# A change to a kernel

A Trainium2 kernel in raw Bass. Each change is traced through the code before it is run; then its result is given, and at the end why.

## The inputs

From the reference program:

~~~python
kernel_name = 'mk_vit_tower_d2_tok_img768_r4_bd6747'
~~~

The reference program's inputs, by name, type and shape:

~~~text
x: float32 [16, 3, 96, 96]
L0_tok_ln_gamma: float32 [3840]
L0_tok_ln_beta: float32 [3840]
L0_tok_W: float32 [192, 3840]
L0_tok_b: float32 [192]
L0_attn_Wqkv: float32 [576, 192]
L0_attn_Wproj: float32 [192, 192]
L0_attn_bproj: float32 [192]
L0_attn_s_q: float32 []
L0_attn_s_k: float32 []
L0_attn_s_v: float32 []
L0_attn_s_attn: float32 []
L0_attn_s_after: float32 []
L0_ffn_router_w: float32 [192, 8]
L0_ffn_router_b: float32 [8]
L0_ffn_w1: float32 [8, 192, 512]
L0_ffn_w2: float32 [8, 192, 512]
L0_ffn_w3: float32 [8, 512, 192]
L1_attn_ln1_w: float32 [192]
L1_attn_ln1_b: float32 [192]
L1_attn_ln2_w: float32 [192]
L1_attn_ln2_b: float32 [192]
L1_attn_in_proj_w: float32 [902, 192]
L1_attn_conv_w: float32 [512, 4]
L1_attn_conv_b: float32 [512]
L1_attn_dt_bias: float32 [6]
L1_attn_A_log: float32 [6]
L1_attn_D_skip: float32 [6]
L1_attn_ssm_norm_w: float32 [384]
L1_attn_out_proj_w: float32 [192, 384]
L1_attn_fc1_w: float32 [768, 192]
L1_attn_fc2_w: float32 [192, 384]
L1_ffn_router_w: float32 [8, 192]
L1_ffn_Wg: float32 [8, 768, 192]
L1_ffn_Wu: float32 [8, 768, 192]
L1_ffn_Wd: float32 [8, 192, 768]
~~~

## The kernel

This version passes the check below. Parts that the changes do not touch are left out, as marked.

~~~python
from contextlib import ExitStack
import numpy as np
import concourse.bass as bass
from concourse import mybir
ALU = mybir.AluOpType
ACT = mybir.ActivationFunctionType
F32 = mybir.dt.float32
BF16 = mybir.dt.bfloat16
I32 = mybir.dt.int32
U32 = mybir.dt.uint32
AX = mybir.AxisListType
P = 128
IMGS, CH, SIDE, PATCH = 16, 3, 96, 16
GRID = SIDE // PATCH
NTOK = GRID * GRID
T = IMGS * NTOK
TT = (T + P - 1) // P
TPAD = TT * P
LAST = T - (TT - 1) * P
D, DH, DM = 192, 96, 2
HB = IMGS // 2 * NTOK
WIN = GRID + 1
NWIN = IMGS * WIN * WIN
NCH = CH * 2 * 4
NALL = NCH + CH * 2
RING = 12
KTOK = PATCH * PATCH * CH * 5
PAIRS = IMGS // 2
HEADS, HD = 12, 16
HH = HEADS // 2
QLO, QHI, AHI = -4.0, 3.0, 7.0
MAGIC = 12582912.0
EPS = 1e-5
E = 8
SSH, SSD, SSN = 6, 64, 64
DI = SSH * SSD
DC = 4
HP = DI // P
SEG = NTOK + DC - 1
M1_TILES = (T + E * (P - 1)) // P
M2_TILES = (2 * T + E * (P - 1)) // P
M1_H, M2_H = 512, 768
REM = D - P
DW = 2 * P
M1_BUFS, M2_BUFS = 8, 6
W_LOADS = 5
MAMBA_AT, ATTENTION_AT = 23 * 1024, 56 * 1024
WARM_START, WARM_SCORES, WARM_SORTED, WARM_NORM = 8, 12, (7, 7), 14
WEFF = (3, 6, 9, 12)
TILE_BANK = (4, 5, 6, 7, 1)
SUMS = 8
DX = D + 2
ORDER = (TT - 1,) + tuple(range(TT - 1))
N_CONST = 43
W2 = 2 * HH * NTOK
SEGW = SSH * NTOK
SPLITS = ((0, P, slice(REM, P)), (REM, D, slice(0, REM)))
Q_RUNS = ((0, 0, DH), (1, DH, 2 * DH), (0, 2 * DH, 3 * DH), (1, 3 * DH, 4 * DH))
V_RUNS = ((0, 2 * D, 3 * D),)
IN_RUNS = ((0, 0, 2 * P), (1, 2 * P, DI), (0, DI, DI + P), (1, DI + P, 2 * DI + P), (0, 2 * DI + P, 2 * DI + P + SSH))
FC_RUNS = ((0, 0, DI), (1, DI, 2 * DI))
RW_RUNS = ((0, 0, E),)
IN_PAIRS = ((2 * DI + P, 2 * DI), (DI, DI + P), (0, DI + 2 * P), (P, 2 * P))
# ... lines 64 to 78 left out
def build(nc, A, out):
    with ExitStack() as ctx:
        def sb(name, shape, dt=F32, scope=ctx):
            return scope.enter_context(nc.sbuf_tensor(name, shape, dt))
        ps = ctx.enter_context(nc.psum_tensor("ps", [P, 8, 512], F32))
        def row_of(b, n, parts=P):
            return ps[0:parts, b:b + n, :].rearrange("p b n -> p (b n)")
        def two_halves(b, parts=P):
            return ps[0:parts, b:b + 2, 0:HB]
        def scratch(name, rows, cols, dt):
            return nc.dram_tensor(name, (rows, cols), dt, kind="Internal").ap()
# ... lines 90 to 106 left out
        root = sb("root", [P, 1])
        magic_t = sb("magic_t", [P, 1])
        neg_magic = sb("neg_magic", [P, 1])
        neg_r = sb("neg_r", [P, P])
        tile_m = sb("tile_m", [P, M2_TILES])
        spare = sb("spare", [P, 2, M2_TILES])
        token_val = sb("token_val", [P, 2, TT, 4], BF16)
        minus = sb("minus", [P, E - 1])
        busy = sb("busy", [P, 512], BF16)
        wqkv = sb("wqkv", [P, 2, 3 * D])
# ... lines 117 to 137 left out
        xn = sb("xn", [P, TT, D])
# ... lines 139 to 159 left out
        slotf = sb("slotf", [P, 2, TT])
        slot_m = sb("slot_m", [P, 2, TT])
        slot_r = sb("slot_r", [P, 2, TT])
        inv = sb("inv", [P, 4, M2_TILES])
        row_f = sb("row_f", [P, 2, M2_TILES])
        src_id = sb("src_id", [P, M2_TILES], I32)
        row_id = sb("row_id", [P, M2_TILES], I32)
        teb = sb("teb", [1, M2_TILES - E, E - 1])
# ... lines 168 to 171 left out
        def weight_buffers(m, n, hid):
            arena = ExitStack()
            bufs = [(sb(f"wup{m}_{b}", [P, 3 * hid], scope=arena),
                     sb(f"wdn{m}_{b}", [P, hid // P, D], scope=arena)) for b in range(n)]
            arena.close()
            return bufs
        wbuf = [weight_buffers(0, M1_BUFS, M1_H), weight_buffers(1, M2_BUFS, M2_H)]
        arena = ExitStack()
# ... lines 180 to 199 left out
        arena = ExitStack()
# ... lines 201 to 218 left out
        arena = ExitStack()
        sb("below_routing", [P, M2_BUFS * (3 * M2_H + M2_H // P * D)], scope=arena)
        at_r = sb("at_r", [P, 2 * TT, P], BF16, scope=arena)
        at_n = sb("at_n", [P, 2 * TT, M2_TILES], BF16, scope=arena)
        val_n = sb("val_n", [P, 2 * TT, 4, M2_TILES], BF16, scope=arena)
        sg = sb("sg", [P, 2, M2_H // 2], scope=arena)
        ht = sb("ht", [P, 2, 2, M2_H // 2], scope=arena)
        ysb = [sb("ysb0", [P, 2, D], BF16, scope=arena), sb("ysb1", [P, 2, D], scope=arena)]
        yg = [sb("yg0", [P, 1, TT, D], BF16, scope=arena), sb("yg1", [P, 2, TT, D], scope=arena)]
        xg = sb("xg", [P, M2_TILES, DW], scope=arena)
        xgt = sb("xgt", [P, 2, M2_TILES * P], scope=arena)
        arena.close()
        arena = ExitStack()
        sb("below_mamba", [P, MAMBA_AT // 4], scope=arena)
        xpad = sb("xpad", [P, HP + 1, IMGS, SEG], scope=arena)
# ... lines 234 to 253 left out
        S = {n: ctx.enter_context(nc.semaphore(n)) for n in """
# ... lines 255 to 257 left out
            g_const g_pad g_sq a_beta g_wout g_hb g_ssm
            v_c v_rp v_rs v_top a_s1 a_pstd a_cv a_dtr a_ssr v_wug v_weff v_acc v_h v_bn v_mv v_xn v_xt v_qe v_ki v_vi v_pre v_clip v_oi v_ot
            v_var v_lg v_oh v_te v_gt v_ht v_cv v_u v_one g_mix a_root v_id v_src v_inv v_la g_av v_gm v_mix v_dtx v_ys v_yz
            v_x2 v_fc v_cs
            a_sq a_xp a_s12 a_std a_xt a_qf a_vf a_at a_of a_ot a_ex a_gt a_sg a_y a_cp a_z a_xs a_dt
            a_dec a_ysq a_fc
            p_ch p_st p_ht p_tr p_qk p_v p_sc p_av p_otr p_proj p_lg p_rk p_inv p_gt p_gu p_y p_in p_dt p_g
            p_seg p_xs p_ys p_ssq p_out p_fc p_f2""".split()}
        d_y = (S["d_ya"], S["d_yb"])
        MOE = (dict(n=M1_TILES, hid=M1_H, k=1, w12=A["m1_w12"], w3=A["m1_w3"], before=0, bufs=M1_BUFS),
               dict(n=M2_TILES, hid=M2_H, k=2, w12=A["m2_w12"], w3=A["m2_w3"], before=M1_TILES, bufs=M2_BUFS))
        for r in MOE:
            r["groups"] = [(0, 1), (1, 2)] + [(i, i + 2) for i in range(2, r["n"], 2)]
            r["group_of"] = [i for i, (lo, hi) in enumerate(r["groups"]) for _ in range(lo, hi)]
        GROUPS = [0, len(MOE[0]["groups"])]
        def weight_uses(m, j):
            b = j % MOE[m]["bufs"]
            uses = j // MOE[m]["bufs"] + 1
            if m == 1:
                uses += len(range(b, M1_TILES, M1_BUFS))
            return b, uses
        def rows_gathered(m, i):
            lo, hi = MOE[m]["groups"][i]
            rows = hi - lo
            if m == 1 and i < len(MOE[0]["groups"]):
                lo, hi = MOE[0]["groups"][i]
                rows += hi - lo
            return 16 * rows
        N_ATT, N_SSM, N_FIRST = 16 * 26, 16 * 40, 14
# ... lines 287 to 289 left out
            def load(dst, src, s):
                sp.dma_start(dst, src).then_inc(S[s], 16)
# ... lines 292 to 302 left out
            def rows_of(dst, name, lo, hi, cols, at, s):
                src = A[name]
                while lo < hi:
                    m, p = divmod(lo, DH)
                    n = min(hi - lo, DH - p)
                    load(dst[at:at + n, cols[0]:cols[1]], src[p:p + n, m, cols[2]:cols[3]], s)
                    lo, at = lo + n, at + n
            def split(dst, name, runs, s, shift=0):
                for v, c0, c1 in runs:
                    lo, hi, part = SPLITS[v]
                    cols = (c0 - shift, c1 - shift, c0, c1)
                    rows_of(dst[:, 0], name, lo, hi, cols, 0, s)
                    rows_of(dst[:, 1], name, (hi, 0)[v], (D, lo)[v], cols, part.start, s)
# ... lines 316 to 351 left out
            def token_rows(m):
                sp.wait_ge(S["v_xn"], TT * (2 if m == 0 else 6))
                rows = token_x[m].rearrange("(t p) d -> p t d", p=P)
                load(rows[:, :, 0:D], xn[:], "d_tx")
                load(rows[:, :, D:DW], xn[:, :, P:D], "d_tx")
            def later_experts(m, first):
                r = MOE[m]
                for j in range(first, r["n"]):
                    if j == E:
                        sp.wait_ge(S["v_te"], m + 1)
                    sp.wait_ge(S["p_y"], j - r["bufs"] + 1 + r["before"])
                    if j < E:
                        expert_weights(m, j)
                    else:
                        expert_weights(m, j, sp.value_load(te[0:1, j - E:j - E + 1], min_val=0, max_val=E - 1))
            def results(m):
                r = MOE[m]
                for b in range(2):
                    sp.wait_ge(d_y[b], 8 * (r["n"] + r["before"]))
                for k in range(r["k"]):
                    y = token_y[m][k * TPAD:(k + 1) * TPAD, :].rearrange("(t p) d -> p t d", p=P)
                    s = ("d_yg", "d_yg2")[k]
                    load(yg[m][:, k, 0:TT - 1, :], y[:, 0:TT - 1], s)
                    load(yg[m][0:LAST, k, TT - 1, :], y[0:LAST, TT - 1], s)
# ... lines 376 to 402 left out
        def _(pool):
            g = nc.gpsimd
            made = [0]
            def const(ins):
                made[0] += 1
                ins.then_inc(S["g_const"], 1)
                pool.wait_ge(S["g_const"], made[0])
# ... lines 410 to 425 left out
            assert made[0] == N_FIRST
            g.memset(xt[:, :, T:TPAD], 0.0).then_inc(S["g_pad"], 1)
            g.memset(xtp[:, :, :, NTOK:64], 0.0).then_inc(S["g_pad"], 1)
            n_sq = [0]
            def step(ins):
                n_sq[0] += 1
                ins.then_inc(S["g_sq"], 1)
                pool.wait_ge(S["g_sq"], n_sq[0])
# ... lines 434 to 464 left out
            const(g.iota(iota_t[:], pattern=[[1, M2_TILES - E], [-1, E - 1]], base=E - 2, channel_multiplier=0,
                         allow_small_or_imprecise_dtypes=True))
            def iota(out, pattern, base=0, channel_multiplier=0):
                const(g.iota(out, pattern=pattern, base=base, channel_multiplier=channel_multiplier,
                             allow_small_or_imprecise_dtypes=True))
            iota(neg_r[:], [[-1, P]])
            const(g.tensor_scalar(neg_r[:], neg_r[:], 1.0 / P, None, ALU.mult))
            iota(tile_m[:], [[1, M2_TILES]])
            const(g.tensor_scalar(tile_m[:], tile_m[:], MAGIC, None, ALU.add))
            for m in range(2):
                iota(spare[:, m], [[P, M2_TILES]], base=(m + 1) * TPAD, channel_multiplier=1)
            tv = token_val[:].rearrange("p k t c -> p c k t")
            iota(tv[:, 0], [[0, 2], [0, TT]], channel_multiplier=1)
            iota(tv[:, 1], [[0, 2], [1, TT]])
            iota(tv[:, 2], [[1, 2], [0, TT]])
            const(g.memset(tv[:, 3], 1.0))
            assert made[0] == N_CONST
            pool.wait_ge(S["v_h"], TT)
            g.memset(ki[:, :, :, NTOK:64], 0.0).then_inc(S["g_pad"], 1)
            g.memset(vi[:], 0.0).then_inc(S["g_pad"], 1)
            g.memset(at[:, :, W2:512], 0.0).then_inc(S["g_pad"], 1)
            g.memset(ot[:, :, T:TPAD], 0.0).then_inc(S["g_pad"], 1)
            pool.wait_ge(S["d_att"], N_ATT)
            g.tensor_tensor(hb[:], h[:], bproj[:].unsqueeze(1).broadcast_to([P, TT, D]), ALU.add)\
# ... lines 489 to 492 left out
            def experts_io(m):
                r = MOE[m]
                n, before = r["n"], r["before"]
                pool.wait_ge(S["v_src"], m + 1)
                pool.wait_ge(S["d_tx"], 32 * (m + 1))
                for j in range(n):
                    g.indirect_dma_start(
                        xg[:, j, :], None, token_x[m],
                        bass.IndirectOffsetOnAxis(ap=src_id[:, j:j + 1], axis=0))\
                        .then_inc(S[f"d_xg{r['group_of'][j]}"], 16)
                pool.wait_ge(S["v_id"], m + 1)
                for j in range(n):
                    pool.wait_ge(S["a_y"], j + 1 + before)
                    g.indirect_dma_start(
                        token_y[m], bass.IndirectOffsetOnAxis(ap=row_id[:, j:j + 1], axis=0),
                        ysb[m][:, j % 2, :], None).then_inc(d_y[j % 2], 16)
            experts_io(0)
            pool.wait_ge(S["v_h"], 3 * TT)
            g.memset(xpad[:, :, :, 0:DC - 1], 0.0).then_inc(S["g_ssm"], 1)
            g.memset(xst[:, :, :, NTOK:64], 0.0).then_inc(S["g_ssm"], 1)
            g.memset(bt[:, :, NTOK:64], 0.0).then_inc(S["g_ssm"], 1)
            g.memset(yt[:, :, T:TPAD], 0.0).then_inc(S["g_ssm"], 1)
            g.memset(dtr[:, :, NTOK:64], 0.0).then_inc(S["g_ssm"], 1)
            g.memset(ssr[:, T:TPAD], 0.0).then_inc(S["g_ssm"], 1)
            pool.wait_ge(S["v_la"], 1)
            g.tensor_tensor(av[:].rearrange("p j h n -> p (j h) n"),
# ... lines 519 to 523 left out
            for j in range(1, PAIRS, 2):
                pool.wait_ge(S["a_dec"], j // 2 + 1)
                g.tensor_tensor(mix[:, j], dec[:, j].unsqueeze(2).broadcast_to([P, SSH, 2, NTOK]),
                                gm[:, j].unsqueeze(1).broadcast_to([P, SSH, 2, NTOK]), ALU.mult)\
                    .then_inc(S["g_mix"], 1)
            pool.wait_ge(S["v_x2"], TT)
            g.tensor_tensor(hb[:], h[:], x2[:], ALU.add).then_inc(S["g_hb"], 1)
            experts_io(1)
        @block.scalar
        def _(act):
            a = nc.scalar
            for c in range(CH):
                act.wait_ge(S[f"d_x{c}"], 16)
                for k in range(8):
# ... lines 538 to 550 left out
                    act.wait_ge(S["d_gam"], 32)
                    act.wait_ge(S["v_weff"], WEFF[n // 4 if n < 8 else c + 1] - 2)
                    a.activation(wall[:, n, :], wall[:, n, :], ACT.Copy, scale=bet[:, n:n + 1])\
                        .then_inc(S["a_beta"], 1)
# ... lines 555 to 568 left out
            def deviations(i, twice=False):
                for t in range(TT):
                    act.wait_ge(S["v_mv"], TT * (i - 1) + t + 1)
                    a.activation(std[:, t:t + 1], mv[:, t, 1:2], ACT.Sqrt,
                                 bias=eps2_t[:] if twice else eps_t[:], scale=1.0 + EPS if twice else 1.0)\
                        .then_inc(S["a_std"], 1)
            def transposed(i, padded=False, ln=None):
                act.wait_ge(S["p_tr"], 2 * i - 1)
                act.wait_ge(S["g_pad"], 2)
# ... lines 578 to 582 left out
                if ln is None:
                    a.copy(dst, src).then_inc(S["a_xt"], 1)
                else:
                    act.wait_ge(S["d_ssm"], N_SSM)
                    a.activation(dst, src, ACT.Identity, bias=ln[:, 1, 0:1],
                                 scale=ln[:, 0, 0:1]).then_inc(S["a_xt"], 1)
            transposed(1, padded=True)
            act.wait_ge(S["v_cs"], 3)
            for r in range(4):
                if r == 2:
# ... lines 593 to 614 left out
            def experts(m):
# ... lines 616 to 621 left out
                a.activation(ex8[:, :, s], below[:, :, s], ACT.Exp).then_inc(S["a_ex"], 1)
                def gathered(i):
                    lo, hi = r["groups"][i]
                    act.wait_ge(S["p_gt"], 2 * (GROUPS[m] + i) + 1)
                    a.copy(xgt[:, 0, lo * P:hi * P], ps[:, 6, 0:(hi - lo) * P]).then_inc(S["a_gt"], 1)
                def silu(j, s):
                    act.wait_ge(S["p_gu"], j * 2 + (s + 1 + 2 * before))
                    a.activation(sg[:, s, 0:half], ps[:, 2 * s, 0:half], ACT.Silu).then_inc(S["a_sg"], 1)
                def result(j):
                    act.wait_ge(S["p_y"], j + (1 + before))
                    if j >= 2:
                        act.wait_ge(d_y[j % 2], j // 2 * 16 + 8 * before)
                    a.copy(ysb[m][:, j % 2, :], ps[:, 4 + j % 2, 0:D]).then_inc(S["a_y"], 1)
                gathered(0)
                for j in range(n):
                    if j == 0:
                        gathered(1)
# ... lines 639 to 680 left out
            for q in range(4):
                act.wait_ge(S["p_seg"], q + 1)
                a.activation(dec[:, 2 * q:2 * q + 2].rearrange("p j h n -> p (j h n)"),
                             ps[:, q, 0:2 * SEGW], ACT.Exp).then_inc(S["a_dec"], 1)
            for r in range(HP):
                act.wait_ge(S["v_yz"], r + 1)
                a.activation(ysq[:, r, 0:T], yt[:, r, 0:T], ACT.Square).then_inc(S["a_ysq"], 1)
            a.activation(root[:], eps_t[:], ACT.Sqrt).then_inc(S["a_root"], 1)
            act.wait_ge(S["p_ssq"], 1)
            a.copy(ssr[:, 0:T].rearrange("p (b n) -> p b n", b=2), two_halves(6, 1)).then_inc(S["a_ssr"], 1)
            act.wait_ge(S["p_ssq"], 2)
            a.activation(std2[:], ps[:, 3, 0:TT], ACT.Sqrt, bias=eps_t[:], scale=1.0 / DI)\
# ... lines 693 to 701 left out
        def _(dve):
            v = nc.vector
            chain = [0]
            def link(ins):
                chain[0] += 1
                ins.then_inc(S["v_c"], 1)
                dve.wait_ge(S["v_c"], chain[0])
# ... lines 709 to 750 left out
            def moments(i, t):
                dve.wait_ge(S["p_ht"], i + 1)
                if i == 0:
                    dve.wait_ge(S["a_s1"], 1)
                link(v.tensor_scalar(negmu[:, t:t + 1], ps[:, TILE_BANK[t], D:D + 1], -1.0 / KTOK, None, ALU.mult))
                link(v.scalar_tensor_tensor(out=var[:, t:t + 1], in0=negmu[:, t:t + 1], scalar=negmu[:, t:t + 1],
                                            in1=mom[:, t:t + 1], op0=ALU.mult, op1=ALU.subtract))
                v.tensor_scalar(nvar[:, t:t + 1], var[:, t:t + 1], 0.0, None, ALU.min).then_inc(S["v_var"], 1)
# ... lines 759 to 772 left out
            def normalised_first(i, t):
                dve.wait_ge(S["a_std"], i + 1)
                v.reciprocal(rstd[:, t:t + 1], std[:, t:t + 1]).then_inc(S["v_rs"], 1)
                dve.wait_ge(S["v_rs"], i + 1)
                v.tensor_scalar(xn[:, t, :], h[:, t, :], mv[:, t, 0:1], rstd[:, t:t + 1],
                                ALU.subtract, ALU.mult).then_inc(S["v_xn"], 1)
            def statistics(i, t, src, between=None):
                v.bn_stats(st6[:, t, :], src[:, t, :]).then_inc(S["v_bn"], 1)
                if between is not None:
                    between()
                dve.wait_ge(S["v_bn"], TT * (i - 1) + t + 1)
                v.bn_aggr(mv[:, t, :], st6[:, t, :]).then_inc(S["v_mv"], 1)
            def layer_norm(i, tile, src, ready, base, stds, dst=xn):
                n_r = TT * (i - 1)
                def reciprocal(t):
                    dve.wait_ge(S["a_std"], stds + t + 1)
                    v.reciprocal(rstd[:, t:t + 1], std[:, t:t + 1]).then_inc(S["v_rs"], 1)
                def normalised(t):
                    dve.wait_ge(S["v_rs"], n_r + t + 1)
                    v.tensor_scalar(dst[:, t, :], src[:, t, :], mv[:, t, 0:1], rstd[:, t:t + 1],
                                    ALU.subtract, ALU.mult).then_inc(S["v_xn"], 1)
# ... lines 794 to 828 left out
            v.tensor_tensor(c_sc[:, 1:2], c_sc[:, 3:4], rsc[:, 4:5], ALU.mult).then_inc(S["v_cs"], 1)
# ... lines 830 to 858 left out
            for q in range(4):
                dve.wait_ge(S["a_of"], q + 1)
                j2 = slice(2 * q, 2 * q + 2)
                link(v.tensor_scalar(oc[:, j2], of[:, j2], MAGIC, QLO, ALU.subtract, ALU.max))
                v.tensor_scalar(oi[:, j2], oc[:, j2], QHI, None, ALU.min).then_inc(S["v_oi"], 1)
            dve.wait_ge(S["p_otr"], 2)
            v.tensor_copy(ot[:, 1, 0:T].rearrange("p (b n) -> p b n", n=NTOK),
# ... lines 866 to 868 left out
            def attended(t):
                dve.wait_ge(S["p_proj"], t + 1)
                v.scalar_tensor_tensor(out=h[:, t, :], in0=ps[:, TILE_BANK[t], 0:D], scalar=scales[:, 4:5],
                                       in1=hb[:, t, :], op0=ALU.mult, op1=ALU.add).then_inc(S["v_h"], 1)
            def experts(m, tile):
# ... lines 874 to 896 left out
                if K == 1:
                    v.tensor_copy(ohb[:], oh[:, 0]).then_inc(S["v_oh"], 1)
                    v.tensor_tensor(below[:], logit[:], top8[:, :, 0:1].broadcast_to([P, TT, E]),
                                    ALU.subtract).then_inc(S["v_lg"], 1)
                else:
                    v.tensor_tensor(ohb[:], oh[:, 0], oh[:, 1], ALU.add).then_inc(S["v_oh"], 1)
                    v.tensor_tensor(below[:, :, 0:1], top8[:, :, 1:2], top8[:, :, 0:1],
                                    ALU.subtract).then_inc(S["v_lg"], 1)
                dve.wait_ge(S["p_rk"], m + 1)
                ranks = ps[:, 7, 0:TT * E].rearrange("p (t e) -> p t e", e=E)
# ... lines 907 to 918 left out
                link(v.tensor_tensor(pick[:, 0:K], rank_b[:].unsqueeze(1).broadcast_to([P, K, TT, E]),
                                     oh[:, 0:K], ALU.mult))
                link(v.tensor_reduce(slotf[:, 0:K], pick[:, 0:K], AX.X, ALU.add))
                link(v.tensor_scalar(slot_m[:, 0:K], slotf[:, 0:K], -(P - 1) / (2 * P), MAGIC, ALU.add, ALU.add))
                link(v.scalar_tensor_tensor(out=slot_r[:, 0:K], in0=slot_m[:, 0:K], scalar=MAGIC,
                                            in1=slotf[:, 0:K], op0=ALU.subtract, op1=ALU.subtract))
                kt = K * TT
                link(v.tensor_tensor(at_n[:, 0:kt, 0:n], slot_m[:, 0:K].rearrange("p k t -> p (k t)").unsqueeze(2)
                                     .broadcast_to([P, kt, n]),
                                     tile_m[:, 0:n].unsqueeze(1).broadcast_to([P, kt, n]), ALU.is_equal))
                link(v.tensor_tensor(val_n[:, 0:kt, :, 0:n], at_n[:, 0:kt, 0:n].unsqueeze(2)
                                     .broadcast_to([P, kt, 4, n]),
                                     token_val[:, 0:K].rearrange("p k t c -> p (k t) c").unsqueeze(3)
                                     .broadcast_to([P, kt, 4, n]), ALU.mult))
                v.tensor_tensor(at_r[:, 0:kt, :], slot_r[:, 0:K].rearrange("p k t -> p (k t)").unsqueeze(2)
                                .broadcast_to([P, kt, P]),
                                neg_r[:].unsqueeze(1).broadcast_to([P, kt, P]), ALU.is_equal)\
                    .then_inc(S["v_inv"], 1)
                dve.wait_ge(S["p_inv"], m + 1)
                link(v.tensor_copy(inv[:, :, 0:n], ps[:, 5, 0:4 * n].rearrange("p (c n) -> p c n", n=n)))
                v.scalar_tensor_tensor(out=src_id[:, 0:n], in0=inv[:, 1, 0:n], scalar=float(P),
                                       in1=inv[:, 0, 0:n], op0=ALU.mult, op1=ALU.add).then_inc(S["v_src"], 1)
                dve.wait_ge(S["a_ex"], m + 1)
                if K == 1:
                    link(v.tensor_reduce(gsum[:], ex8[:], AX.X, ALU.add))
                    link(v.reciprocal(gate[:, 0], gsum[:]))
                else:
                    link(v.tensor_scalar(gsum[:], ex8[:, :, 0], 1.0, None, ALU.add))
                    link(v.reciprocal(gate[:, 0], gsum[:]))
                    link(v.tensor_tensor(gate[:, 1], gate[:, 0], ex8[:, :, 0], ALU.mult))
                link(v.scalar_tensor_tensor(out=row_f[:, 0, 0:n], in0=inv[:, 2, 0:n], scalar=float(TPAD),
                                            in1=inv[:, 0, 0:n], op0=ALU.mult, op1=ALU.add))
                link(v.scalar_tensor_tensor(out=row_f[:, 0, 0:n], in0=inv[:, 1, 0:n], scalar=float(P),
                                            in1=row_f[:, 0, 0:n], op0=ALU.mult, op1=ALU.add))
                link(v.tensor_scalar(row_f[:, 1, 0:n], inv[:, 3, 0:n], -1.0, 1.0, ALU.mult, ALU.add))
                link(v.tensor_tensor(row_f[:, 1, 0:n], row_f[:, 1, 0:n], spare[:, m, 0:n], ALU.mult))
                v.tensor_tensor(row_id[:, 0:n], row_f[:, 0, 0:n], row_f[:, 1, 0:n], ALU.add)\
                    .then_inc(S["v_id"], 1)
                link(v.tensor_tensor(teb[:, 0:n - E, :], base_e[0:1, 1:E].unsqueeze(1).broadcast_to([1, n - E, E - 1]),
                                     iota_t[:, 0:n - E, :], ALU.is_le))
                link(v.tensor_reduce(tef[:, 0:n - E], teb[:, 0:n - E, :], AX.X, ALU.add))
                v.tensor_scalar(te[:, 0:n - E], tef[:, 0:n - E], float(E - 1), None, ALU.min).then_inc(S["v_te"], 1)
                def gathered(i):
                    lo, hi = r["groups"][i]
                    dve.wait_ge(S["p_gt"], 2 * (GROUPS[m] + i) + 2)
                    v.tensor_copy(xgt[:, 1, lo * P:hi * P], ps[:, 7, 0:(hi - lo) * P])\
                        .then_inc(S["v_gt"], 1)
                def product(j, s):
                    dve.wait_ge(S["a_sg"], j * 2 + (s + 1 + 2 * before))
                    v.tensor_tensor(ht[:, j % 2, s, 0:half], sg[:, s, 0:half], ps[:, 2 * s + 1, 0:half], ALU.mult)\
                        .then_inc(S["v_ht"], 1)
                gathered(0)
                for j in range(n):
                    if j == 0:
                        gathered(1)
# ... lines 974 to 977 left out
            def routed(t):
                rows = P if t < TT - 1 else LAST
                dve.wait_ge(S["d_yg"], 32)
                v.scalar_tensor_tensor(out=h[0:rows, t, :], in0=yg[0][0:rows, 0, t, :],
                                       scalar=gate[0:rows, 0, t:t + 1], in1=h[0:rows, t, :],
                                       op0=ALU.mult, op1=ALU.add).then_inc(S["v_h"], 1)
# ... lines 984 to 987 left out
            for t in range(TT):
                v.tensor_scalar(xn[:, t, :], h[:, t, :], mv[:, t, 0:1], rstd2[:, t:t + 1],
                                ALU.subtract, ALU.mult).then_inc(S["v_xn"], 1)
            transposed(3, padded=True, ln=ln1)
            v.tensor_scalar(nega[:, 2], alog[:], 88.7, None, ALU.min).then_inc(S["v_u"], 1)
            dve.wait_ge(S["p_dt"], 2)
            link(v.tensor_tensor(dtw[:, 0], ps[:, 4, 0:PAIRS * SSH].rearrange("p (j h) -> p j h", h=SSH),
# ... lines 995 to 999 left out
            dve.wait_ge(S["a_dt"], 2)
            v.tensor_scalar(dtw[:, 3], dtw[:, 2], 1.0, None, ALU.add).then_inc(S["v_one"], 1)
            dve.wait_ge(S["v_one"], 1)
            link(v.reciprocal(dtw[:, 5], dtw[:, 3]))
# ... lines 1004 to 1060 left out
            def scanned(t):
                dve.wait_ge(S["p_out"], t + 1)
                v.scalar_tensor_tensor(out=x2[:, t, :], in0=ps[:, TILE_BANK[t], 0:D],
                                       scalar=rstd2[:, t:t + 1], in1=xn[:, t, :], op0=ALU.mult, op1=ALU.add)\
                    .then_inc(S["v_x2"], 1)
# ... lines 1066 to 1073 left out
            def fed_forward(t):
                dve.wait_ge(S["p_f2"], t + 1)
                v.tensor_tensor(h[:, t, :], ps[:, TILE_BANK[t], 0:D], hb[:, t, :], ALU.add)\
                    .then_inc(S["v_h"], 1)
# ... lines 1078 to 1088 left out
        def _(pe):
            mm = nc.tensor.matmul
            def keep_busy(bank, n):
                for _ in range(n):
                    mm(ps[:, bank, :], busy[:, 0:P], busy[:], start=True, stop=True)
            pe.wait_ge(S["g_const"], N_FIRST)
            keep_busy(0, WARM_START)
            def chunk(n, t):
                return mm(ps[:, TILE_BANK[t], 0:D + 1], xp[:, n % RING, t * P:t * P + P], weff[:, n, 0:D + 1],
                          start=(n == 0), stop=(n == NCH - 1))
# ... lines 1099 to 1139 left out
            def windows(m, b, rows=slice(0, P)):
                return xtp[rows, m, 8 * b:8 * b + 8, 0:NTOK]
            def paired(outs, w, cols, moving):
                for v in range(2):
                    c0, c1 = cols[v]
                    for b in range(2):
                        mm(outs[v][b], w[:, 0, c0:c1], moving(v, b), start=True, stop=False)
                for b in range(2):
                    done = []
                    for v in range(2):
                        c0, c1 = cols[v]
                        rows = SPLITS[v][2]
                        done.append(mm(outs[v][b], w[rows, 1, c0:c1], moving(1 - v, b, rows), start=False, stop=True))
                return done
# ... lines 1154 to 1190 left out
            def attend(j):
                if j == 0:
                    pe.wait_ge(S["v_vi"], 2)
                pe.wait_ge(S["a_at"], j + 1)
                for i in range(2):
                    for hh in range(HEADS):
                        ins = mm(ps[64 * i:64 * i + 64, j // 2, (j % 2) * D + hh * HD:(j % 2) * D + (hh + 1) * HD],
                                 at[:, j % 2, hh * NTOK:hh * NTOK + 64], vi[:, i, j, hh * HD:(hh + 1) * HD],
                                 start=True, stop=True)
                ins.then_inc(S["p_av"], 1)
# ... lines 1201 to 1223 left out
            def experts(m_):
# ... lines 1225 to 1233 left out
                ins.then_inc(S["p_lg"], 1)
                pe.wait_ge(S["v_oh"], m_ + 1)
                for t in range(TT):
                    for u in range(t):
# ... lines 1238 to 1241 left out
                    ins = mm(ps[:, 7, TT * E:TT * E + E], onesb[0:k, :], ohb[0:k, t, :], start=(t == 0),
                             stop=(t == TT - 1))
                ins.then_inc(S["p_rk"], 1)
                pe.wait_ge(S["v_inv"], m_ + 1)
                for i in range(r["k"] * TT):
                    k = P if i % TT < TT - 1 else LAST
                    ins = mm(ps[:, 5, 0:4 * n], at_r[0:k, i, :],
                             val_n[0:k, i, :, 0:n], start=(i == 0), stop=(i == r["k"] * TT - 1))
                ins.then_inc(S["p_inv"], 1)
                def gathered(i):
                    lo, hi = r["groups"][i]
                    pe.wait_ge(S[f"d_xg{i}"], rows_gathered(m_, i))
                    if i >= 1:
                        pe.wait_ge(S["a_gt"], GROUPS[m_] + i)
                        pe.wait_ge(S["v_gt"], GROUPS[m_] + i)
                    for m in range(2):
                        for c in range(hi - lo):
                            ins = nc.tensor.transpose(ps[:, 6 + m, c * P:c * P + P],
                                                      xg[:, lo + c, m * P:m * P + P], ident[:])
                        ins.then_inc(S["p_gt"], 1)
                pe.wait_ge(S["v_src"], m_ + 1)
                keep_busy(0, WARM_SORTED[m_])
                gathered(0)
                def up_main(j, s):
                    up, _ = wbuf[m_][j % r["bufs"]]
                    if s == 0:
                        b, uses = weight_uses(m_, j)
                        pe.wait_ge(S[f"d_wb{b}"], 16 * W_LOADS * uses)
                        pe.wait_ge(S["a_gt"], GROUPS[m_] + r["group_of"][j] + 1)
                        pe.wait_ge(S["v_gt"], GROUPS[m_] + r["group_of"][j] + 1)
                    if j >= 1:
                        pe.wait_ge(S["v_ht"], 2 * (j - 1 + before) + s + 1)
                    for g in range(2):
                        for c in range(tiles):
                            col = g * hid + (s * tiles + c) * P
                            mm(ps[:, 2 * s + g, c * P:c * P + P], up[:, col:col + P],
                               xgt[:, 0, j * P:j * P + P], start=(c == 0), stop=False)
                def up_rest(j, s):
                    up, _ = wbuf[m_][j % r["bufs"]]
                    for c in range(tiles):
                        col = 2 * hid + (s * tiles + c) * P
                        for g in range(2):
                            rows = slice(REM * g, REM * g + REM)
                            ins = mm(ps[:, 2 * s + g, c * P:c * P + P], up[rows, col:col + P],
                                     xgt[rows, 1, j * P:j * P + P], start=False, stop=(c == tiles - 1))
                    ins.then_inc(S["p_gu"], 1)
                def down(j):
                    _, dn = wbuf[m_][j % r["bufs"]]
                    pe.wait_ge(S["v_ht"], 2 * (j + before) + 2)
                    if j >= 2:
                        pe.wait_ge(S["a_y"], j + (before - 1))
                    for c in range(2 * tiles):
                        ins = mm(ps[:, 4 + j % 2, 0:D], ht[:, j % 2, c // tiles, c % tiles * P:c % tiles * P + P],
                                 dn[:, c, :], start=(c == 0), stop=(c == 2 * tiles - 1))
                    ins.then_inc(S["p_y"], 1)
# ... lines 1297 to 1312 left out
            for i, pair in enumerate(IN_PAIRS):
# ... lines 1314 to 1331 left out
                else:
                    done[0].then_inc(S["p_dt" if i == 0 else "p_in"], 1)
                    done[1].then_inc(S["p_in"], 1)
            pe.wait_ge(S["g_av"], 1)
# ... lines 1336 to 1349 left out
            def token_major(j):
                if j == 1:
                    pe.wait_ge(S["v_gm"], 1)
                if j >= 2:
                    pe.wait_ge(S["v_dtx"], j - 1)
                for r in range(HP):
                    ins = nc.tensor.transpose(ps[:, 6 + j % 2, r * P:r * P + P],
                                              xst[:, r, 2 * j:2 * j + 2, :].rearrange("p i n -> p (i n)"),
                                              ident[:])
                ins.then_inc(S["p_xs"], 1)
# ... lines 1360 to 1400 left out
            def halves(m, b, rows=slice(0, P)):
                return xt[rows, m, HB * b:HB * b + HB]
# ... lines 1403 to 1415 left out
def _halves(w):
    return w.reshape(DM, DH, -1).transpose(1, 0, 2)
def _chunks(w):
    return w.reshape(-1, P, w.shape[-1]).transpose(1, 0, 2)
def _patch_rows(w):
    n = w.shape[0]
    w = w.reshape(n, 2, 8, 2, 8, 5, CH)
    sh = np.stack([w[..., s, :] for s in (1, 3, 4, 2)])
    sh = sh.transpose(4, 3, 5, 6, 2, 0, 1)
    sh = sh.reshape(P, NCH, n)
    un = w[..., 0, :]
    un = un[:, ::-1, :, ::-1]
    un = un.transpose(3, 2, 4, 5, 1, 0).reshape(P, CH * 2, n)
    return sh, un
def _rows(w):
    return np.broadcast_to(w.reshape(1, -1), (P, w.size))
def kernel(**inputs):
# ... lines 1433 to 1456 left out
    L = "L1_attn_"
# ... lines 1458 to 1471 left out
    for name, arr in a.items():
        arrays["in_" + name] = np.ascontiguousarray(arr)
        aps[name] = nc.dram_tensor("in_" + name, arr.shape, mybir.dt.from_np(arr.dtype),
                                   kind="ExternalInput").ap()
    out = nc.dram_tensor("out_h", (T, D), F32, kind="ExternalOutput").ap()
# ... lines 1477 to 1480 left out
~~~

## The check

Each version is built for the chip and then run in the instruction-level simulator with its race detector on. The run must end, and the outputs must be finite and agree with the reference within bounds. A version can fail by a data race, a semaphore race, a deadlock, NaN or inf, wrong values, a read of memory that it has not written, or a refusal by the build. The simulator fills memory that was never written with NaN and refuses most reads of bytes that still belong to an earlier tile. The race detector takes semaphore waits and drains, with what follows from them, as order. Queue order serves between TensorE's matmuls and transposes, except in the row-tile case below; on another engine it does not order a compute instruction's write after an earlier compute instruction's read, whatever the distance. It also counts as data races, when nothing orders them, two engines on one PSUM bank and 32-partition quadrant, reads included; two matmuls from different row tiles of one tiling mode into one bank and quadrant; and two Pool instructions in which different Q7 cores both read or both write the same 16 partitions, the cores being counted from each operand's start partition. A wait on an engine's compute instruction covers its earlier compute instructions. Most reads of SBUF or PSUM bytes last written under another tensor's name are refused, padding included.

## Change 1, to the kernel above

~~~diff
--- before.py
+++ after.py
@@ -45,7 +45,7 @@
 M1_BUFS, M2_BUFS = 8, 6
 W_LOADS = 5
 MAMBA_AT, ATTENTION_AT = 23 * 1024, 56 * 1024
-WARM_START, WARM_SCORES, WARM_SORTED, WARM_NORM = 8, 12, (7, 7), 14
+WARM_START, WARM_SCORES, WARM_SORTED, WARM_NORM = 8, 12, (5, 5), 14
 WEFF = (3, 6, 9, 12)
 TILE_BANK = (4, 5, 6, 7, 1)
 SUMS = 8
@@ -107,10 +107,11 @@
         root = sb("root", [P, 1])
         magic_t = sb("magic_t", [P, 1])
         neg_magic = sb("neg_magic", [P, 1])
-        neg_r = sb("neg_r", [P, P])
+        neg_r = sb("neg_r", [P, P], BF16)
+        pos_r = sb("pos_r", [P, P], BF16)
         tile_m = sb("tile_m", [P, M2_TILES])
-        spare = sb("spare", [P, 2, M2_TILES])
-        token_val = sb("token_val", [P, 2, TT, 4], BF16)
+        less_spare = sb("less_spare", [P, 2, M2_TILES])
+        token_val = sb("token_val", [P, 2, TT, 3], BF16)
         minus = sb("minus", [P, E - 1])
         busy = sb("busy", [P, 512], BF16)
         wqkv = sb("wqkv", [P, 2, 3 * D])
@@ -160,8 +161,7 @@
         slotf = sb("slotf", [P, 2, TT])
         slot_m = sb("slot_m", [P, 2, TT])
         slot_r = sb("slot_r", [P, 2, TT])
-        inv = sb("inv", [P, 4, M2_TILES])
-        row_f = sb("row_f", [P, 2, M2_TILES])
+        unused = sb("unused", [P, M2_TILES])
         src_id = sb("src_id", [P, M2_TILES], I32)
         row_id = sb("row_id", [P, M2_TILES], I32)
         teb = sb("teb", [1, M2_TILES - E, E - 1])
@@ -220,13 +220,14 @@
         sb("below_routing", [P, M2_BUFS * (3 * M2_H + M2_H // P * D)], scope=arena)
         at_r = sb("at_r", [P, 2 * TT, P], BF16, scope=arena)
         at_n = sb("at_n", [P, 2 * TT, M2_TILES], BF16, scope=arena)
-        val_n = sb("val_n", [P, 2 * TT, 4, M2_TILES], BF16, scope=arena)
+        val_n = sb("val_n", [P, 2 * TT, 3, M2_TILES], BF16, scope=arena)
         sg = sb("sg", [P, 2, M2_H // 2], scope=arena)
         ht = sb("ht", [P, 2, 2, M2_H // 2], scope=arena)
         ysb = [sb("ysb0", [P, 2, D], BF16, scope=arena), sb("ysb1", [P, 2, D], scope=arena)]
         yg = [sb("yg0", [P, 1, TT, D], BF16, scope=arena), sb("yg1", [P, 2, TT, D], scope=arena)]
         xg = sb("xg", [P, M2_TILES, DW], scope=arena)
         xgt = sb("xgt", [P, 2, M2_TILES * P], scope=arena)
+        one_first = sb("one_first", [P, TT, P], scope=arena)
         arena.close()
         arena = ExitStack()
         sb("below_mamba", [P, MAMBA_AT // 4], scope=arena)
@@ -258,9 +259,9 @@
             g_const g_pad g_sq a_beta g_wout g_hb g_ssm
             v_c v_rp v_rs v_top a_s1 a_pstd a_cv a_dtr a_ssr v_wug v_weff v_acc v_h v_bn v_mv v_xn v_xt v_qe v_ki v_vi v_pre v_clip v_oi v_ot
             v_var v_lg v_oh v_te v_gt v_ht v_cv v_u v_one g_mix a_root v_id v_src v_inv v_la g_av v_gm v_mix v_dtx v_ys v_yz
-            v_x2 v_fc v_cs
+            v_x2 v_fc v_cs v_f0 v_first v_val
             a_sq a_xp a_s12 a_std a_xt a_qf a_vf a_at a_of a_ot a_ex a_gt a_sg a_y a_cp a_z a_xs a_dt
-            a_dec a_ysq a_fc
+            a_dec a_ysq a_fc a_f1
             p_ch p_st p_ht p_tr p_qk p_v p_sc p_av p_otr p_proj p_lg p_rk p_inv p_gt p_gu p_y p_in p_dt p_g
             p_seg p_xs p_ys p_ssq p_out p_fc p_f2""".split()}
         d_y = (S["d_ya"], S["d_yb"])
@@ -270,6 +271,7 @@
             r["groups"] = [(0, 1), (1, 2)] + [(i, i + 2) for i in range(2, r["n"], 2)]
             r["group_of"] = [i for i, (lo, hi) in enumerate(r["groups"]) for _ in range(lo, hi)]
         GROUPS = [0, len(MOE[0]["groups"])]
+        RESTS = [0, len(MOE[0]["groups"]) - 1]
         def weight_uses(m, j):
             b = j % MOE[m]["bufs"]
             uses = j // MOE[m]["bufs"] + 1
@@ -469,15 +471,15 @@
                              allow_small_or_imprecise_dtypes=True))
             iota(neg_r[:], [[-1, P]])
             const(g.tensor_scalar(neg_r[:], neg_r[:], 1.0 / P, None, ALU.mult))
+            const(g.tensor_scalar(pos_r[:], neg_r[:], -1.0, None, ALU.mult))
             iota(tile_m[:], [[1, M2_TILES]])
             const(g.tensor_scalar(tile_m[:], tile_m[:], MAGIC, None, ALU.add))
             for m in range(2):
-                iota(spare[:, m], [[P, M2_TILES]], base=(m + 1) * TPAD, channel_multiplier=1)
+                iota(less_spare[:, m], [[-P, M2_TILES]], base=-(m + 1) * TPAD, channel_multiplier=-1)
             tv = token_val[:].rearrange("p k t c -> p c k t")
             iota(tv[:, 0], [[0, 2], [0, TT]], channel_multiplier=1)
-            iota(tv[:, 1], [[0, 2], [1, TT]])
-            iota(tv[:, 2], [[1, 2], [0, TT]])
-            const(g.memset(tv[:, 3], 1.0))
+            iota(tv[:, 1], [[0, 2], [P, TT]])
+            iota(tv[:, 2], [[TPAD, 2], [P, TT]])
             assert made[0] == N_CONST
             pool.wait_ge(S["v_h"], TT)
             g.memset(ki[:, :, :, NTOK:64], 0.0).then_inc(S["g_pad"], 1)
@@ -495,7 +497,7 @@
                 n, before = r["n"], r["before"]
                 pool.wait_ge(S["v_src"], m + 1)
                 pool.wait_ge(S["d_tx"], 32 * (m + 1))
-                for j in range(n):
+                for j in range(1, n):
                     g.indirect_dma_start(
                         xg[:, j, :], None, token_x[m],
                         bass.IndirectOffsetOnAxis(ap=src_id[:, j:j + 1], axis=0))\
@@ -632,7 +634,10 @@
                     if j >= 2:
                         act.wait_ge(d_y[j % 2], j // 2 * 16 + 8 * before)
                     a.copy(ysb[m][:, j % 2, :], ps[:, 4 + j % 2, 0:D]).then_inc(S["a_y"], 1)
-                gathered(0)
+                act.wait_ge(S["p_gt"], 2 * GROUPS[m] + 2)
+                a.copy(xgt[:, 0, 0:P], ps[:, 6, 0:P]).then_inc(S["a_gt"], 1)
+                for i in range(2):
+                    a.copy(xgt[REM * i:REM * i + REM, 1, 0:P], ps[REM:P, 7, 0:P]).then_inc(S["a_f1"], 1)
                 for j in range(n):
                     if j == 0:
                         gathered(1)
@@ -919,25 +924,38 @@
                 link(v.tensor_tensor(pick[:, 0:K], rank_b[:].unsqueeze(1).broadcast_to([P, K, TT, E]),
                                      oh[:, 0:K], ALU.mult))
                 link(v.tensor_reduce(slotf[:, 0:K], pick[:, 0:K], AX.X, ALU.add))
+                for t in range(TT):
+                    ins = v.tensor_scalar(one_first[:, t, :], pos_r[:], slotf[:, 0, t:t + 1], None, ALU.is_equal)
+                    if K == 1:
+                        ins.then_inc(S["v_first"], 1)
+                    else:
+                        ins.then_inc(S["v_f0"], 1)
                 link(v.tensor_scalar(slot_m[:, 0:K], slotf[:, 0:K], -(P - 1) / (2 * P), MAGIC, ALU.add, ALU.add))
+                if K == 2:
+                    for t in range(TT):
+                        dve.wait_ge(S["v_f0"], t + 1)
+                        v.scalar_tensor_tensor(out=one_first[:, t, :], in0=pos_r[:], scalar=slotf[:, 1, t:t + 1],
+                                               in1=one_first[:, t, :], op0=ALU.is_equal, op1=ALU.add)\
+                            .then_inc(S["v_first"], 1)
                 link(v.scalar_tensor_tensor(out=slot_r[:, 0:K], in0=slot_m[:, 0:K], scalar=MAGIC,
                                             in1=slotf[:, 0:K], op0=ALU.subtract, op1=ALU.subtract))
                 kt = K * TT
                 link(v.tensor_tensor(at_n[:, 0:kt, 0:n], slot_m[:, 0:K].rearrange("p k t -> p (k t)").unsqueeze(2)
                                      .broadcast_to([P, kt, n]),
                                      tile_m[:, 0:n].unsqueeze(1).broadcast_to([P, kt, n]), ALU.is_equal))
-                link(v.tensor_tensor(val_n[:, 0:kt, :, 0:n], at_n[:, 0:kt, 0:n].unsqueeze(2)
-                                     .broadcast_to([P, kt, 4, n]),
-                                     token_val[:, 0:K].rearrange("p k t c -> p (k t) c").unsqueeze(3)
-                                     .broadcast_to([P, kt, 4, n]), ALU.mult))
-                v.tensor_tensor(at_r[:, 0:kt, :], slot_r[:, 0:K].rearrange("p k t -> p (k t)").unsqueeze(2)
-                                .broadcast_to([P, kt, P]),
-                                neg_r[:].unsqueeze(1).broadcast_to([P, kt, P]), ALU.is_equal)\
-                    .then_inc(S["v_inv"], 1)
+                v.tensor_tensor(val_n[:, 0:kt, 0:K + 1, 0:n], at_n[:, 0:kt, 0:n].unsqueeze(2)
+                                .broadcast_to([P, kt, K + 1, n]),
+                                token_val[:, 0:K, :, 0:K + 1].rearrange("p k t c -> p (k t) c").unsqueeze(3)
+                                .broadcast_to([P, kt, K + 1, n]), ALU.mult).then_inc(S["v_val"], 1)
+                for i in range(kt):
+                    v.tensor_scalar(at_r[:, i, :], neg_r[:], slot_r[:, i // TT, i % TT:i % TT + 1], None,
+                                    ALU.is_equal).then_inc(S["v_inv"], 1)
                 dve.wait_ge(S["p_inv"], m + 1)
-                link(v.tensor_copy(inv[:, :, 0:n], ps[:, 5, 0:4 * n].rearrange("p (c n) -> p c n", n=n)))
-                v.scalar_tensor_tensor(out=src_id[:, 0:n], in0=inv[:, 1, 0:n], scalar=float(P),
-                                       in1=inv[:, 0, 0:n], op0=ALU.mult, op1=ALU.add).then_inc(S["v_src"], 1)
+                v.tensor_copy(src_id[:, 0:n], ps[:, 5, 0:n]).then_inc(S["v_src"], 1)
+                link(v.scalar_tensor_tensor(out=unused[:, 0:n], in0=ps[:, 5, K * n:K * n + n], scalar=1.0,
+                                            in1=less_spare[:, m, 0:n], op0=ALU.subtract, op1=ALU.mult))
+                v.tensor_tensor(row_id[:, 0:n], ps[:, 5, (K - 1) * n:K * n], unused[:, 0:n], ALU.add)\
+                    .then_inc(S["v_id"], 1)
                 dve.wait_ge(S["a_ex"], m + 1)
                 if K == 1:
                     link(v.tensor_reduce(gsum[:], ex8[:], AX.X, ALU.add))
@@ -946,14 +964,6 @@
                     link(v.tensor_scalar(gsum[:], ex8[:, :, 0], 1.0, None, ALU.add))
                     link(v.reciprocal(gate[:, 0], gsum[:]))
                     link(v.tensor_tensor(gate[:, 1], gate[:, 0], ex8[:, :, 0], ALU.mult))
-                link(v.scalar_tensor_tensor(out=row_f[:, 0, 0:n], in0=inv[:, 2, 0:n], scalar=float(TPAD),
-                                            in1=inv[:, 0, 0:n], op0=ALU.mult, op1=ALU.add))
-                link(v.scalar_tensor_tensor(out=row_f[:, 0, 0:n], in0=inv[:, 1, 0:n], scalar=float(P),
-                                            in1=row_f[:, 0, 0:n], op0=ALU.mult, op1=ALU.add))
-                link(v.tensor_scalar(row_f[:, 1, 0:n], inv[:, 3, 0:n], -1.0, 1.0, ALU.mult, ALU.add))
-                link(v.tensor_tensor(row_f[:, 1, 0:n], row_f[:, 1, 0:n], spare[:, m, 0:n], ALU.mult))
-                v.tensor_tensor(row_id[:, 0:n], row_f[:, 0, 0:n], row_f[:, 1, 0:n], ALU.add)\
-                    .then_inc(S["v_id"], 1)
                 link(v.tensor_tensor(teb[:, 0:n - E, :], base_e[0:1, 1:E].unsqueeze(1).broadcast_to([1, n - E, E - 1]),
                                      iota_t[:, 0:n - E, :], ALU.is_le))
                 link(v.tensor_reduce(tef[:, 0:n - E], teb[:, 0:n - E, :], AX.X, ALU.add))
@@ -967,7 +977,6 @@
                     dve.wait_ge(S["a_sg"], j * 2 + (s + 1 + 2 * before))
                     v.tensor_tensor(ht[:, j % 2, s, 0:half], sg[:, s, 0:half], ps[:, 2 * s + 1, 0:half], ALU.mult)\
                         .then_inc(S["v_ht"], 1)
-                gathered(0)
                 for j in range(n):
                     if j == 0:
                         gathered(1)
@@ -1242,33 +1251,54 @@
                     ins = mm(ps[:, 7, TT * E:TT * E + E], onesb[0:k, :], ohb[0:k, t, :], start=(t == 0),
                              stop=(t == TT - 1))
                 ins.then_inc(S["p_rk"], 1)
-                pe.wait_ge(S["v_inv"], m_ + 1)
-                for i in range(r["k"] * TT):
-                    k = P if i % TT < TT - 1 else LAST
-                    ins = mm(ps[:, 5, 0:4 * n], at_r[0:k, i, :],
-                             val_n[0:k, i, :, 0:n], start=(i == 0), stop=(i == r["k"] * TT - 1))
-                ins.then_inc(S["p_inv"], 1)
+                def first_tile():
+                    for t in range(TT):
+                        k = P if t < TT - 1 else LAST
+                        pe.wait_ge(S["v_first"], TT * m_ + t + 1)
+                        for m in range(2):
+                            ins = mm(ps[:, 6 + m, 0:P], xn[0:k, t, REM * m:REM * m + P], one_first[0:k, t, :], start=(t == 0), stop=(t == TT - 1))
+                    ins.then_inc(S["p_gt"], 2)
+                def sources():
+                    kt, o = r["k"] * TT, r["k"] * n
+                    pe.wait_ge(S["v_val"], m_ + 1)
+                    for i in range(kt):
+                        k = P if i % TT < TT - 1 else LAST
+                        pe.wait_ge(S["v_inv"], TT * m_ + i + 1)
+                        v0, v1 = val_n[0:k, i, 0, 0:n], val_n[0:k, i, 1, 0:n]
+                        if m_ == 1:
+                            v0 = v0.unsqueeze(1).broadcast_to([k, 2, n])
+                            v1 = val_n[0:k, i, 1:3, 0:n]
+                        mm(ps[:, 5, 0:o], at_r[0:k, i, :], v0, start=(i == 0), stop=False)
+                        mm(ps[:, 5, 0:o], at_r[0:k, i, :], v1, start=False, stop=False)
+                        ins = mm(ps[:, 5, o:o + n], at_r[0:k, i, :], at_n[0:k, i, 0:n], start=False,
+                                 stop=(i == kt - 1))
+                    ins.then_inc(S["p_inv"], 1)
                 def gathered(i):
                     lo, hi = r["groups"][i]
                     pe.wait_ge(S[f"d_xg{i}"], rows_gathered(m_, i))
-                    if i >= 1:
-                        pe.wait_ge(S["a_gt"], GROUPS[m_] + i)
-                        pe.wait_ge(S["v_gt"], GROUPS[m_] + i)
+                    pe.wait_ge(S["a_gt"], GROUPS[m_] + i)
+                    if i == 1:
+                        pe.wait_ge(S["a_f1"], 2 * m_ + 2)
+                    else:
+                        pe.wait_ge(S["v_gt"], RESTS[m_] + i - 1)
                     for m in range(2):
                         for c in range(hi - lo):
                             ins = nc.tensor.transpose(ps[:, 6 + m, c * P:c * P + P],
                                                       xg[:, lo + c, m * P:m * P + P], ident[:])
                         ins.then_inc(S["p_gt"], 1)
-                pe.wait_ge(S["v_src"], m_ + 1)
                 keep_busy(0, WARM_SORTED[m_])
-                gathered(0)
+                first_tile()
+                sources()
                 def up_main(j, s):
                     up, _ = wbuf[m_][j % r["bufs"]]
                     if s == 0:
                         b, uses = weight_uses(m_, j)
                         pe.wait_ge(S[f"d_wb{b}"], 16 * W_LOADS * uses)
                         pe.wait_ge(S["a_gt"], GROUPS[m_] + r["group_of"][j] + 1)
-                        pe.wait_ge(S["v_gt"], GROUPS[m_] + r["group_of"][j] + 1)
+                        if j == 0:
+                            pe.wait_ge(S["a_f1"], 2 * m_ + 2)
+                        else:
+                            pe.wait_ge(S["v_gt"], RESTS[m_] + r["group_of"][j])
                     if j >= 1:
                         pe.wait_ge(S["v_ht"], 2 * (j - 1 + before) + s + 1)
                     for g in range(2):
@@ -1288,6 +1318,8 @@
                 def down(j):
                     _, dn = wbuf[m_][j % r["bufs"]]
                     pe.wait_ge(S["v_ht"], 2 * (j + before) + 2)
+                    if j == 1:
+                        pe.wait_ge(S["v_id"], m_ + 1)
                     if j >= 2:
                         pe.wait_ge(S["a_y"], j + (before - 1))
                     for c in range(2 * tiles):
~~~

### Trace

1. Inventory in diff order.
- `WARM_SORTED` becomes (5, 5).
- `neg_r` becomes BF16. `pos_r` is new, `spare` becomes `less_spare`, and `token_val` has 3 channels.
- `inv` and `row_f` go; `unused` is new.
- `val_n` has 3 channels; `one_first` [P, 5, 128] F32 is appended to the routing arena.
- New semaphores are `v_f0`, `v_first`, `v_val` and `a_f1`; `RESTS` is new.
- The Pool constants are rewritten, and gathers start at j=1.
- ACT copies the first tile out of banks 6 and 7.
- DVE builds `one_first`, splits `at_r` by i, and reads bank 5 directly for `src_id` and `row_id`. Its `gathered(0)` goes.
- PE gains `first_tile` and `sources`, changes its `a_gt`/`v_gt`/`a_f1` waits, and gets a `v_id` wait in `down(1)`.

2. Sizes: T=576, TT=5, TPAD=640, LAST=64, n=12 for m=0 and 16 for m=1. The groups number 7 and 9, so GROUPS=[0,7] and RESTS=[0,6].

3. Does `assert made[0] == N_CONST` still hold at 43? One `const` is added (`pos_r`) and one removed (the memset of `tv[:, 3]`). The iota calls keep their number, so it does.

4. Are the BF16 constants exact? `neg_r` holds 0..-127, then those over 128: seven bits. `tv[:, 1]` holds 0..512 in steps of 128. `tv[:, 2]` holds 640k+128t, at most 1152 = 9*128. All fit eight significant bits. `pos_r[0]` may be -0.0, which still compares equal to 0 numerically.

5. Is `pos_r` ready when DVE reads it, now ahead of the first use of `tile_m`? No wait stands between `slotf` and the old `at_n` line, so the wait that protected `tile_m` in the passing code lies before the `pick` link. That wait is in omitted lines, and `pos_r` is made before `tile_m`, so it is covered.

6. Does `one_first` select the right tokens? `slot_m` rounds slotf - 127/256, so slotf is slot/128, and `pos_r == slotf` marks exactly slots 0..127. With K=2, `scalar_tensor_tensor` adds the second choice in place after `v_f0 >= t+1`. Only m=1 increments `v_f0`, so the targets 1..5 are right. A token's two slots differ, so every entry is 0 or 1.

7. Feature layout: m=0 uses xn columns 0:128 into bank 6; m=1 uses 64:192 into bank 7, so partitions 64..127 hold features 128..191. ACT copies `ps[REM:P, 7]` to `xgt[0:64, 1]` and `xgt[64:128, 1]`. The old row held `xn[:, :, P:D]` twice, giving the same two halves. Both copies start on quadrant bounds. Unused slots now carry zeros instead of token 0, and their results go to spare rows.

8. Is xn the same data for both m? `token_rows(m)` loads `xn[:]` for both, and PE's transposes for the logits already consumed it (those lines are omitted). The last tile uses k=64, so padding rows do not enter. DVE rewrites xn only after the experts' later PE waits.

9. Bank 5, m=0: at i=0 the first matmul starts and clears the bank's bits. `v1` adds on columns 0:12, and `at_n` with start=False overwrites on 12:24, whose bits are clear. Later i accumulate. Columns 0:12 = p+128t. For m=1, the broadcast `v0` and channels 1:3 give 0:16 = p+128t and 16:32 = p+640k+128t; `at_n` gives 32:48. The destination widths match: o=12 or 32. Operands are all BF16, with sums exact in fp32.

10. `row_id`: (present - 1) * `less_spare` is 0 for a used slot and +spare for an unused one, whose position sum is 0. For K=1 it reads columns 0:n, for K=2 n:2n. The spare values equal the old ones. Each DVE instruction has a single PSUM input, and `unused` passes through `link` before it is read.

11. Bank 5 is now read later, up to `v_id`. Could PE overwrite it? `down(j)` writes bank 4+j%2; down(0) hits 4, down(1) hits 5 and now waits `v_id >= m_+1`. Up-projections use banks 0..3 and gathers 6 and 7. The wait closes it. DVE reaches `v_id` with only `p_inv` needed, so no cycle forms there.

12. Banks 6 and 7: does `first_tile` collide with the rank reads? PE waits `v_first`, issued after the `slotf` link. That wait covers DVE's earlier reads of `ranks`. ACT reads after `p_gt >= 2` (m=0) or 16 (m=1: 14 from seven groups, plus 2). The increment of 2 sits on the last matmul, in PE order. The Trainium skill's summary says compute semaphores step by 1; no printed line shows an increment of 2 refused, so this stays a build risk. `gathered(1)` needs `a_gt >= G+1` and `a_f1 >= 2m+2`, so both banks are free.

13. `v_gt` counts: m=0 has gathered(1..6), six increments = RESTS[1]. gathered(2) wants 1, gathered(6) wants 5, and m=1 gathered(8) wants 6+7=13. `up_main` wants RESTS+group: j=1 → 1, j=11 → 6, m=1 j=15 → 14. Each is the exact copy needed. `a_gt` still counts seven then nine. For j=0, `a_f1` covers both halves of plane 1.

14. `v_inv`: 5 then 10 increments; PE waits 1..5, then 6..15. `v_first` gives 5 per m. `v_val` is one each, and covers `at_n`, written earlier on DVE. `at_r` for m=1 is rewritten after DVE passed `p_inv >= 1`, so its m=0 readers are done.

15. `keep_busy(0, 5)` no longer waits for `v_src`. Who might read bank 0? PE already passed `v_oh`, which covers the DVE logit reads; the printed DVE lines after it, up to `v_id`, read banks 7 and 5. ACT's Exp reads `below` in SBUF. The logit matmul lines are omitted, but no printed reader is left exposed.

16. Gather j=0 is removed: `d_xg0` has no producer now. Its only printed wait was PE's gathered(0), also removed. For i=1, m=1, `rows_gathered` gives 32 from one row in each m, as produced. `xg[:, 0]` is no longer read.

17. `one_first` space: the arena grows by 2560 - 320 = 2240 bytes to 143232, while the fixed part shrinks. The total cannot be formed from what is printed. It is written before PE reads it. Mamba memsets over the arena wait `v_h >= 3*TT`, after the experts. Loads in omitted lines cannot be judged.

18. DVE and ACT order for a cycle: ACT waits for `first_tile`, that for `v_first`, that for `p_rk`. PE `sources` waits only on DVE, and DVE then waits `p_inv` and `a_ex`, which ACT issues before its `p_gt` wait. No loop.

19. Weighing: no fault found. The riskiest new access is DVE's direct read of bank 5 for `row_id`, closed by `pe.wait_ge(S["v_id"], m_ + 1)` in `down(1)`. What remains is the increment of 2 and hidden arena overlaps. The version is expected to pass.

Verdict before the run: it passes the check (chance of passing: 84 in 100).

### Result

The version passed the check. It also gave the right result on a Trainium2 chip.

## Why change 1 passed

A near version read memory that it had not written, or went out of bounds:

~~~text
RuntimeError: Attempt to read data for sbuf tensor sg (id: 154) accessed memory that's potentially conflicting with
  - wall (line 82, 
~~~

From that version to this one:

~~~diff
--- before.py
+++ after.py
@@ -637,6 +637,6 @@
                 act.wait_ge(S["p_gt"], 2 * GROUPS[m] + 2)
                 a.copy(xgt[:, 0, 0:P], ps[:, 6, 0:P]).then_inc(S["a_gt"], 1)
-                for half in range(2):
-                    a.copy(xgt[REM * half:REM * half + REM, 1, 0:P], ps[REM:P, 7, 0:P]).then_inc(S["a_f1"], 1)
+                for i in range(2):
+                    a.copy(xgt[REM * i:REM * i + REM, 1, 0:P], ps[REM:P, 7, 0:P]).then_inc(S["a_f1"], 1)
                 for j in range(n):
                     if j == 0:
~~~

The fragile place is the added ACT loop that fills plane 1 of `xgt`: `for i in range(2):`. It stands in the body of ACT's `experts(m)`, where `silu` writes `sg[:, s, 0:half]`. `silu` takes `half` from the enclosing function, and Python looks it up when `silu` is called, not when it is defined.

The near version differs only in `for half in range(2):`. That loop leaves `half` at 1, so each later `silu` writes one column, `sg[:, s, 0:1]`. DVE's `product`, in its own `experts`, still reads `sg[:, s, 0:half]` at full width. The definition of `half` is left out; it is likely `hid // 2`, 256 for m=0.

Columns from 1 on were never written under the name `sg`, and part of their bytes are still `wall`'s. The message, as far as it is printed, names `sg` and `wall`; the reading instruction is likely the first `product`. The rule is the check's refusal of bytes last written under another tensor's name.

With `i`, `half` keeps its value. The nested `gathered(i)` has `i` as its own parameter, so the loop cannot disturb it. The two copies themselves are the same in both versions, as are their semaphores. On a chip the near version would probably multiply stale bytes into `ht`; not run.

The trace in hindsight. The forecast was right, but no step tested the new loop's variable name, the place where the near version broke. Step 7 checked only the data and partitions of those copies, step 12 only their waits.

Step 5 is false in "no wait stands between `slotf` and the old `at_n` line": the three `link` calls for `slotf`, `slot_m` and `slot_r` each wait on `v_c`; none waits on `g_const`. Its cover for `pos_r` rested on left-out lines, as did steps 8 and 15 in part.

The counts recompute: 7 and 9 groups, `RESTS` 0 and 6, `p_gt` targets 2 and 16, arena 143232 bytes. The result settles two open doubts: the increment of 2 was accepted and ran on the chip, and no hidden arena overlap failed the check.

To carry over. When a loop is added to the body of a function whose nested helpers read its locals, check that the loop variable does not rebind a name such as `half` that a helper called later uses as a slice bound.
